# A change to a kernel

A Trainium2 kernel in raw Bass. Each change is traced through the code before it is run; then its result is given, and at the end why.

## The inputs

From the reference program:

~~~python
kernel_name = 'mk_conv_seq_d4_conv_nchw512_r2_ae8121'
~~~

The reference program's inputs, by name, type and shape:

~~~text
x: float32 [8, 256, 32, 32]
L0_conv_gn_scale: float32 [256]
L0_conv_gn_bias: float32 [256]
L0_conv_qkv_w: float32 [768, 256]
L0_conv_qkv_b: float32 [768]
L0_conv_proj_w: float32 [256, 256]
L0_conv_proj_b: float32 [256]
L1_conv_Wa: float32 [192, 256]
L1_conv_Wo: float32 [256, 128]
L1_conv_gamma: float32 [1]
L2_conv_gn_weight: float32 [256]
L2_conv_gn_bias: float32 [256]
L2_conv_qkv_weight: float32 [768, 256]
L2_conv_qkv_bias: float32 [768]
L2_conv_proj_weight: float32 [256, 256]
L2_conv_proj_bias: float32 [256]
L3_conv_gamma: float32 [256]
L3_conv_beta: float32 [256]
L3_conv_w_qkv: float32 [768, 256]
L3_conv_w_out: float32 [256, 256]
L3_conv_b_out: float32 [256]
~~~

## The kernel

This version passes the check below. Parts that the changes do not touch are left out, as marked.

~~~python
from contextlib import ExitStack
import concourse.bass as bass
from concourse import mybir
F32 = mybir.dt.float32
F32R = mybir.dt.float32r
BF16 = mybir.dt.bfloat16
ALU = mybir.AluOpType
ACT = mybir.ActivationFunctionType
AX_X = mybir.AxisListType.X
P = 128
B = 8
C = 256
N = 1024
T = C // P
HEADS = 8
DH = C // HEADS
HPT = P // DH
QW = 512
NQ = N // QW
KC = N // P
QT = QW // P
HC1 = 32
VC1 = C // 2
EPS = 1e-5
SCALE = float(DH) ** -0.5
SPLIT = 3 * DH
MAXROW = SPLIT
ROWS = MAXROW + 2 * HPT
SCORE_BANKS = 2
MAX_BANKS = 3
PROB_SLOTS = 4
POOLED = 7
LAST_PIECE = 28
ROW_SLOTS = 4
LAG = 2
STEPS = {1: KC // HPT, 2: KC, 3: KC}
MAXIMA = {1: QT * NQ, 2: HPT * QT * NQ, 3: HPT * QT * NQ}
COLS = {name: T * i for i, name in enumerate(
# ... lines 39 to 41 left out
CONST_COLS = 3 * P + T
def normalise(layer):
    return ([("stats", layer, t, i) for t in range(T) for i in range(NQ)]
            + [("norm", layer), ("side", layer, "mean"), ("affine", layer)])
def split_operand(layer, m):
    return [x for i in range(NQ) for x in (("side", layer, "qk", m, i), ("stack", layer, m, i))]
def side(layer, what, n):
    return [("side", layer, what, i) for i in range(n)]
def channel_attention(first):
    if first:
        return ([("load",)] + normalise(0) + [("side", 0, "rows")] + side(0, "turn", KC // 2))
    return ([("side", 0, "gram"), ("side", 0, "keys"), [("side", 0, "logits"), ("softmax0",)]]
            + [("side", 0, x) for x in ("attv", "attb", "projb", "mix")] + side(0, "out", T * NQ))
def before_layer1():
    return split_operand(1, 0) + side(1, "v", 2)
def after_layer1(rest=True):
    more = split_operand(2, 0) + split_operand(2, 1) + side(2, "v", KC // 2)
    return side(1, "out", T * NQ) + [("save",)] + normalise(2) + (more if rest else [])
def spread(first, last, pieces):
    return [(first + (last - first) * (2 * i + 1) // (2 * len(pieces)), x) for i, x in enumerate(pieces)]
def turn(opening, groups, closing=None):
    return opening, groups, closing
def group_sequence():
    end, after = LAST_PIECE, 13
    late2_qk = split_operand(2, 2) + split_operand(2, 3)
    out3 = side(3, "out", T * NQ) + [("store",)]
    late2 = [(2, 0, spread(0, after, late2_qk[:4]) + spread(after, end, late2_qk[4:] + out3))]
    late2_first = [(2, 0, spread(0, end, late2_qk))]
    def layer2(prior, following):
        a = (normalise(3) if prior else []) + [("reload",)] + (channel_attention(True) if following else [])
        q3 = split_operand(3, 0) + split_operand(3, 1) if prior else []
        v3 = side(3, "v", KC // 2) if prior else []
        c = channel_attention(False) if following else []
        return [(2, 1, spread(0, end, a)), (2, 2, spread(0, end, c[:3] + q3 + v3)), (2, 3, spread(0, end, c[3:]))]
    out2 = side(2, "out", T * NQ)
    layer1 = [(1, 0, []), (1, 1, [])]
    q3 = split_operand(3, 2) + split_operand(3, 3)
    early3 = [x for x in q3[:4] if x[0] == "side"]
    def gap(pieces):
        return (None, None, pieces)
    first = ([gap(channel_attention(True) + channel_attention(False) + before_layer1())] + layer1
             + [gap(after_layer1())] + late2_first)
    second = layer2(False, True) + [gap(out2 + before_layer1())] + layer1 + [gap(after_layer1())] + late2_first
    steady = (layer2(True, True)
              + [(3, 0, spread(0, 12, before_layer1()) + spread(after, end, out2), 14), (1, 0, []),
                 (1, 1, [(4, early3[0]), (6, early3[1])]),
                 (3, 1, spread(0, 12, [x for x in q3 if x not in early3]) + spread(after, end, after_layer1(False)), 15),
                 (3, 2, spread(0, end, split_operand(2, 0) + split_operand(2, 1) + side(2, "v", KC // 2))),
                 (3, 3, [])] + late2)
    rest3 = [(3, 1, []), (3, 2, []), (3, 3, []), gap(out3)]
    last2 = layer2(True, False) + [(3, 0, spread(0, after, q3[:4]) + spread(after, end, out2 + q3[4:]))] + rest3
    last3 = ([gap(normalise(3) + split_operand(3, 0) + split_operand(3, 1) + side(3, "v", KC // 2)),
              (3, 0, spread(0, end, q3))] + rest3)
    return [first, second, steady, last2, last3]
RUNS = [1, 1, B - 2, 1, 1]
STEADY = 2
def flat(pieces):
    return [x for piece in pieces for x in (piece if isinstance(piece, list) else [piece])]
def plans():
    out = []
    late = []
    divides = []
    def advance(plan, x):
        if x[0] == "values" and x[3] == 0:
            plan += divides
            divides.clear()
        plan.append(x)
        if x[0] == "finish":
            divides.extend(("divide",) + x[1:] + (i,) for i in range(QT))
    turns = group_sequence()
    for n, groups in enumerate(turns):
        plan = []
        for at, (layer, g, pieces, *first_max) in enumerate(groups):
            if layer is None:
                for x in late:
                    advance(plan, x)
                late = []
                plan += divides + flat(pieces)
                divides.clear()
                following = groups[at + 1] if at + 1 < len(groups) else (None, 0, [])
                if following[0] is not None:
                    plan += [("max", following[0], following[1], a) for a in range(MAXIMA[following[0]])]
                    plan += [("maxrow", following[0], following[1]), ("rowcopy", following[0], following[1])]
                continue
            if at + 1 < len(groups):
                following = groups[at + 1]
            else:
                following = turns[n + 1][0] if n + 1 < len(turns) else (None, 0, [])
            nxt = [("max", following[0], following[1], a) for a in range(MAXIMA[following[0]])] if following[0] else []
            slots = STEPS[layer] * 4
            first_max = first_max[0] if first_max else 0
            last_max = slots - ROW_SLOTS
            n_max = len(nxt)
            placed = 0
            pieces = sorted(pieces, key=lambda x: x[0])
            for s in range(STEPS[layer]):
                for j in range(4):
                    plan.append(("score", layer, g, s, j))
                    slot = 4 * s + j
                    due = n_max * max(0, min(slot, last_max) - first_max + 1) // (last_max - first_max + 1)
                    plan += nxt[placed:due]
                    placed = due
                    if divides:
                        plan.append(divides.pop(0))
                    if following[0] and slot == slots - ROW_SLOTS + 1:
                        plan.append(("maxrow", following[0], following[1]))
                    if following[0] and slot == slots - ROW_SLOTS + 2:
                        plan.append(("rowcopy", following[0], following[1]))
                    while pieces and pieces[0][0] <= 4 * s + j:
                        plan += flat([pieces.pop(0)[1]])
                late.append(("values", layer, g, s))
                if s == STEPS[layer] - 1:
                    plan += flat([x for _, x in pieces])
                    late.append(("finish", layer, g))
                while len([x for x in late if x[0] == "values"]) > LAG:
                    advance(plan, late.pop(0))
                    if late[0][0] == "finish":
                        advance(plan, late.pop(0))
        out.append(plan)
    assert not late
    return out
class Events:
    def __init__(self, all_plans, events_of, weight=lambda e: 1):
        self.rank, self.events, self.weight = [], [], weight
        for plan in all_plans:
            events = [x for e in plan for x in events_of(e)]
            self.events.append(events)
            rank, n = {}, 0
            for e in events:
                n += weight(e)
                rank[e] = n
            self.rank.append(rank)
        self.total = [sum(weight(e) for e in events) for events in self.events]
        self.start = [sum(self.total[j] * RUNS[j] for j in range(i)) for i in range(len(all_plans))]
        self.ahead = 0 if self.start[STEADY] else 1
    def number(self, turn, e):
        return self.start[turn.n] + self.events[turn.n].index(e)
    def events_before(self, turn, here):
        return sum(turn.place[e] < turn.place[here] for e in self.events[turn.n])
    def slot(self, turn, e):
        assert self.total[STEADY] % PROB_SLOTS == 0
        return self.number(turn, e) % PROB_SLOTS
class Turn:
    def __init__(self, eng, all_plans, n, used=()):
        self.eng, self.n, self.plan = eng, n, all_plans[n]
        self.place = {}
        for i, e in enumerate(self.plan):
            self.place[e] = i
        self.base, self.used = {}, set()
        if n == STEADY:
            name = eng.engine.name
            self.values = [eng.alloc_register(f"awaited{i}_{name}") for i in range(2)]
            for i, events in enumerate(used):
                self.base[events] = eng.alloc_register(f"before{i}_{name}")
                eng.reg_mov(self.base[events], events.start[n] + events.ahead)
    def value(self, events, more):
        if self.n != STEADY:
            return events.start[self.n] + events.ahead + more
        self.used.add(events)
        assert events in self.base, events.events[self.n][:3]
        if more == 0:
            return self.base[events]
        self.values.reverse()
        self.eng.reg_add(self.values[0], self.base[events], more)
        return self.values[0]
    def before(self, events):
        return self.value(events, 0)
    def after(self, events, e, less=0):
        return self.value(events, events.rank[self.n][e] - less)
    def until(self, events, here):
        n = sum(events.weight(e) for e in events.events[self.n] if self.place[e] < self.place[here])
        return self.value(events, n)
    def last(self, events, any_of, here, at=None):
        ranks = [events.rank[self.n][e] for e in any_of
                 if e in events.rank[self.n] and self.place[at or e] < self.place[here]]
        if ranks:
            return self.value(events, max(ranks))
        prior = [self.n - 1] + ([self.n] if self.n == STEADY else [])
        back = [events.total[i] - events.rank[i][e] for i in prior for e in any_of
                if i >= 0 and e in events.rank[i]]
        return self.value(events, -min(back)) if back else None
    def steps_back(self, starts, start, n):
        i = starts.events[self.n].index(start) - n
        if i >= 0:
            return starts.events[self.n][i]
        prior = [self.n - 1] + ([self.n] if self.n == STEADY else [])
        found = {starts.events[k][i] for k in prior if k >= 0}
        assert len(found) <= 1
        return found.pop() if found else None
    def end(self):
        assert self.used == set(self.base), [x.events[self.n][:2] for x in set(self.base) - self.used]
        for events, register in self.base.items():
            self.eng.reg_add(register, register, events.total[self.n])
def build(nc, x, wqk0T, wv0, wp0T, rows0, waT1, woT1, wqkv2T, wp2T, wqkv3T, wp3T, cols, consts, scratch, out):
    PLANS = plans()
    def when(test, weight=lambda e: 1):
        return Events(PLANS, lambda e: [e] if test(e) else [], weight)
    LOADS_X = when(lambda e: e[0] == "load", lambda e: 16)
    SAVES = when(lambda e: e[0] == "save", lambda e: 16)
    RELOADS = when(lambda e: e[0] == "reload", lambda e: 16)
    STORES = when(lambda e: e[0] == "store", lambda e: 16)
    SIDE = when(lambda e: e[0] in ("side", "maxrow"))
    MAXES = when(lambda e: e[0] == "max")
    SCORES = when(lambda e: e[0] == "score")
    VALUES = when(lambda e: e[0] == "values")
    GROUPS = when(lambda e: e[0] == "finish")
    MAXROWS = when(lambda e: e[0] == "maxrow")
    NORMS = when(lambda e: e[0] == "norm")
    SOFTMAX0 = when(lambda e: e[0] == "softmax0")
    PIECES = when(lambda e: e[0] == "side" and e[2] == "qk")
    STEP_STARTS = when(lambda e: e[0] == "score" and e[4] == 0)
    def adds(e):
        if e[0] != "values":
            return []
        _, layer, g, s = e
        tiles = range(HPT * s, HPT * (s + 1)) if layer == 1 else [s]
        return [("add", layer, g, a) for a in tiles if a and (layer == 1 or a < POOLED)]
    ADDS = Events(PLANS, adds)
    STACKED = [Events(PLANS, lambda e, s=s: [e] if e[0] == "stack" and e[-1] % 2 == s else [],
                      lambda e: 16 * (6 if e[1] == 1 else 3)) for s in range(2)]
    OWN = {"stats": 1, "norm": 2, "softmax0": 4, "maxrow": 2, "divide": 1}
    def own_steps(e):
        if e[0] == "affine":
            return 6 if e[1] == 0 else 3
        if e[0] == "side":
            return 1 if e[2] == "mean" else 0
        return OWN.get(e[0], 0)
    VSTEPS = when(own_steps, own_steps)
    ctx = ExitStack()
    with ctx:
        def sb(name, shape, dt=F32):
            return ctx.enter_context(nc.sbuf_tensor(name, shape, dt))
        def sem(name):
            return ctx.enter_context(nc.semaphore(name))
# ... lines 276 to 295 left out
        att = sb("att", [P, T, N])
        att1 = att[:, 1, :]
# ... lines 298 to 312 left out
        vT1 = products0[:, :, :, :].rearrange("p a t c -> p (a t c)").rearrange("p (k c) -> p k c", c=VC1)
        vT = {1: vT1, 2: vT2, 3: vT3}
# ... lines 315 to 323 left out
        Q = sb("Q", [P, HEADS, N], F32R)
        K = sb("K", [P, HEADS, N], F32R)
        Q1, K1 = Q[:, HPT, :], K[:, HPT, :]
        maxpart = sb("maxpart", [P, QT * HPT, NQ])
        negmax = sb("negmax", [P, QT * HPT])
        maxsplit = sb("maxsplit", [P, QT * HPT, 2], BF16)
        prob = [sb(f"prob{i}", [P, HPT, QW]) for i in range(PROB_SLOTS)]
        acc = sb("acc", [P, HPT, QW])
        rsum = sb("rsum", [P, QW])
        psum = ctx.enter_context(nc.psum_tensor("psum", [P, 8, QW], F32))
        score_bank = [psum[:, i, :] for i in range(SCORE_BANKS)]
        max_bank = [psum[:, SCORE_BANKS + i, :] for i in range(MAX_BANKS)]
        values_bank = psum[:, 5, :]
# ... lines 337 to 346 left out
        vstep = sem("vstep")
# ... lines 348 to 360 left out
        max_full = sem("max_full")
        max_free = sem("max_free")
        maxsplit_ready = sem("maxsplit_ready")
        score_full = sem("score_full")
        exp_done = sem("exp_done")
        prob_used = sem("prob_used")
        added = sem("added")
        values_done = sem("values_done")
        group_done = sem("group_done")
        turned = sem("turned")
        block = ctx.enter_context(nc.Block())
        SEMAPHORES = [
# ... lines 373 to 375 left out
            (stacked[0], STACKED[0]), (stacked[1], STACKED[1]), (l0_ready, SOFTMAX0), (l0_exp, SOFTMAX0),
            (l0T_ready, SOFTMAX0), (max_full, MAXES), (max_free, MAXES), (maxsplit_ready, MAXROWS),
            (score_full, SCORES), (exp_done, SCORES), (prob_used, VALUES), (added, ADDS), (values_done, GROUPS),
            (group_done, GROUPS)]
        def col(name, t=None):
            a = COLS[name]
            return cols_sb[:, a:a + T] if t is None else cols_sb[:, a + t:a + t + 1]
        def image(ap, b):
            return ap[b].rearrange("(t p) n -> p t n", p=P)
        LOADS = [(wqk0_sb, wqk0T), (wv0_sb, wv0), (wp_sb[0], wp0T), (wa1_sb, waT1), (wqkv_sb[2], wqkv2T),
                 (wp_sb[2], wp2T), (wqkv_sb[3], wqkv3T), (wp_sb[3], wp3T)]
        N_LOADS = len(LOADS) + 4
        def head_rows(j):
            return slice(DH * j, DH * (j + 1))
        def run(eng, program, used):
            for n in range(len(PLANS)):
                b = Turn(eng, PLANS, n, used)
                if n == STEADY:
                    with eng.Fori(n - 1, n - 1 + RUNS[n]) as number:
                        program(b, number)
                        b.end()
                else:
                    program(b, sum(RUNS[:n]) - 1)
        @block.sync
        def _(sp):
            for semaphore, events in SEMAPHORES:
                if events.ahead:
                    sp.sem_inc(semaphore, events.ahead)
            for dst, src in LOADS:
                sp.dma_start(dst[:, :, :], src.rearrange("(t p) o -> p t o", p=P)).then_inc(loaded, 16)
            sp.dma_start(wo1_sb[:, :], woT1).then_inc(loaded, 16)
            sp.dma_start(rows0_sb[:, :], rows0).then_inc(loaded, 16)
            sp.dma_start(cols_sb[:, :], cols).then_inc(loaded, 16)
            sp.dma_start(const_sb[:, :], consts).then_inc(loaded, 16)
            def program(b, number):
                for e in b.plan:
                    if e[0] == "load":
                        done = b.last(NORMS, [("norm", 2)], e)
                        if done is not None:
                            sp.wait_ge(h_ready, done)
                        sp.dma_start(xa[:, :, :], image(x, number + 1)).then_inc(x_loaded, 16)
                    elif e[0] == "save":
                        sp.wait_ge(side_free, b.after(SIDE, ("side", 1, "out", T * NQ - 1)))
                        sp.dma_start(image(scratch, number + 1), xa[:, :, :]).then_inc(saved, 16)
                    elif e[0] == "reload":
                        done = b.last(NORMS, [("norm", 3)], e)
                        if done is not None:
                            sp.wait_ge(h_ready, done)
                        sp.wait_ge(saved, b.last(SAVES, [("save",)], e))
                        sp.dma_start(xb[:, :, :], image(scratch, number)).then_inc(reloaded, 16)
                    elif e[0] == "stack":
                        _, layer, m, i = e
                        t, s, part = m // 2, m % 2, slice(i * QW, (i + 1) * QW)
                        low = b.after(PIECES, ("side", layer, "qk", m, i))
                        users = [(2, T * NQ - 1)] if layer == 1 else [(user, NQ * t + NQ - 1) for user in (2, 3)]
                        if layer != 1 and t == T - 1:
                            users.append((1, NQ - 1))
                        used = b.last(SCORES, [("score", user, g, STEPS[user] - 1, 3) for user, g in users], e)
                        if used is not None:
                            sp.wait_ge(score_full, used)
                        sp.wait_ge(lo_ready, low)
                        if layer == 1:
                            q, k = slice(0, HC1), slice(HC1, 2 * HC1)
                            for dst, r, src in ((Q1, 0, hi[i][q]), (Q1, 1, hi[i][q]), (Q1, 2, lo[i][q]),
                                                (K1, 0, hi[i][k]), (K1, 1, lo[i][k]), (K1, 2, hi[i][k])):
                                sp.dma_start(dst[DH * r:DH * (r + 1), part].bitcast(F32),
                                             src.bitcast(F32)).then_inc(stacked[i], 16)
                        else:
                            dst = (Q, K)[s]
                            for r, src in enumerate((hi[i], hi[i], lo[i]) if s == 0 else (hi[i], lo[i], hi[i])):
                                sp.dma_start(dst[DH * r:DH * (r + 1), HPT * t:HPT * (t + 1), part].bitcast(F32),
                                             src[:, :].bitcast(F32)).then_inc(stacked[i], 16)
                    elif e[0] == "store":
                        sp.wait_ge(side_free, b.after(SIDE, ("side", 3, "out", T * NQ - 1)))
                        sp.dma_start(image(out, number - 1), hb[:, :, :]).then_inc(stored, 16)
            run(sp, program, [NORMS, SIDE, SCORES, PIECES, SAVES])
            sp.wait_ge(stored, STORES.ahead + 16 * B)
        @block.gpsimd
        def _(pool):
            pool.memset(K[MAXROW:ROWS, :, :].bitcast(F32), 0.0).then_inc(kones, 1)
            for j in range(HPT):
                for t in range(T):
                    pool.wait_ge(kones, 1 + 2 * (T * j + t))
                    pool.memset(K[MAXROW:MAXROW + 2 * j + 2, HPT * t + j, :].bitcast(F32), 1.0).then_inc(kones, 1)
                    pool.wait_ge(kones, 2 + 2 * (T * j + t))
                    pool.memset(K[MAXROW:MAXROW + max(2 * j, 1), HPT * t + j, :].bitcast(F32),
                                0.0 if j else 1.0).then_inc(kones, 1)
            pool.wait_ge(set_up, 4)
            def program(b, number):
                for e in b.plan:
                    if e[0] == "affine":
                        pool.wait_ge(var_ready, b.after(NORMS, ("norm", e[1])))
                        pool.tensor_tensor(rstd[:, :], gvar[:, :], half_power[:, :], ALU.pow).then_inc(rstd_ready, 1)
                    elif e[0] == "values":
                        _, layer, g, s = e
                        slot, before = prob[VALUES.slot(b, e)], prob[VALUES.slot(b, e) - 1]
                        for add in adds(e):
                            a = add[3]
                            j = a % HPT if layer == 1 else HPT - 1
                            pool.wait_ge(exp_done, b.last(SCORES, [("score", layer, g, s, j)], e))
                            if layer == 1:
                                total, this, first = acc[:, 0, :], slot[:, j, :], slot[:, 0, :]
                            else:
                                total, this, first = acc[:, :, :], slot[:, :, :], before[:, :, :]
                            if a == 1:
                                pool.wait_ge(values_done, b.until(GROUPS, e))
                            else:
                                pool.wait_ge(added, b.after(ADDS, add, 1))
                            pool.tensor_tensor(total, first if a == 1 else total, this, ALU.add).then_inc(added, 1)
            run(pool, program, [NORMS, SCORES, GROUPS, ADDS])
        @block.scalar
        def _(act):
            act.wait_ge(loaded, 16 * N_LOADS)
            act.activation(ident_bf[:, :], const_sb[:, IDENT:IDENT + P], ACT.Identity).then_inc(set_up, 1)
            def program(b, number):
                for e in b.plan:
# ... lines 492 to 534 left out
                    elif e[0] == "softmax0":
                        act.wait_ge(l0_ready, b.after(SOFTMAX0, e))
                        act.activation(l0[:, :, :], l0[:, :, :], ACT.Exp, scale=SCALE).then_inc(l0_exp, 1)
                    elif e[0] in ("maxrow", "rowcopy"):
                        _, layer, g = e
                        if e[0] == "maxrow":
                            act.wait_ge(side_full, b.after(SIDE, e))
                        if layer == 1:
                            if e[0] == "rowcopy":
# ... lines 544 to 549 left out
                                           side_bank[MAXROW:ROWS, :].unsqueeze(1).broadcast_to([2 * HPT, half, QW]))
                            if e[0] == "rowcopy":
                                ins.then_inc(side_free, 1)
                    elif e[0] == "score":
                        _, layer, g, s, j = e
                        start = ("score", layer, g, s, 0)
                        if j == 0:
                            lead = STEP_STARTS.start[b.n] - VALUES.start[b.n]
                            used = lead + STEP_STARTS.events[b.n].index(start) + 1 - PROB_SLOTS
                            if VALUES.start[b.n] + used > 0:
                                act.wait_ge(prob_used, b.value(VALUES, used))
                            old = b.steps_back(STEP_STARTS, start, PROB_SLOTS)
                            if old is not None:
                                _, old_layer, old_g, old_s, _ = old
                                a = HPT * old_s + HPT - 1 if old_layer == 1 else max(1, old_s)
                                if old_layer == 1 or old_s < POOLED:
                                    at = ("values", old_layer, old_g, old_s if old_layer == 1 else a)
                                    act.wait_ge(added, b.last(ADDS, [("add", old_layer, old_g, a)], e, at))
                        act.wait_ge(score_full, b.after(SCORES, e))
                        act.activation(prob[STEP_STARTS.slot(b, start)][:, j, :],
                                       score_bank[(SCORES.rank[b.n][e] - 1) % SCORE_BANKS], ACT.Exp,
                                       scale=1.0 if layer == 1 else SCALE).then_inc(exp_done, 1)
            run(act, program, [NORMS, STORES, SIDE, STACKED[0], STACKED[1], SOFTMAX0, SCORES, VALUES, ADDS])
        @block.vector
        def _(dve):
            dve.wait_ge(loaded, 16 * N_LOADS)
# ... lines 576 to 580 left out
            def program(b, number):
                for e in b.plan:
                    steps = [0]
                    def own(ins):
                        steps[0] += 1
                        ins.then_inc(vstep, 1)
                        dve.wait_ge(vstep, b.after(VSTEPS, e, own_steps(e) - steps[0]))
# ... lines 588 to 631 left out
                    elif e[0] == "side":
# ... lines 633 to 660 left out
                        elif what == "out":
# ... lines 662 to 679 left out
                            if i == T * NQ - 1:
                                dve.wait_ge(side_free, b.after(SIDE, e))
                    elif e[0] == "max":
                        _, layer, g, a = e
                        dve.wait_ge(max_full, b.after(MAXES, e))
                        bank = max_bank[(MAXES.rank[b.n][e] - 1) % MAX_BANKS]
                        dve.tensor_reduce(maxpart[:, a // NQ, a % NQ:a % NQ + 1], bank, AX_X,
                                          ALU.max).then_inc(max_free, 1)
                    elif e[0] == "maxrow":
                        _, layer, g = e
                        n = MAXIMA[layer] // NQ
                        dve.wait_ge(max_free, b.after(MAXES, ("max", layer, g, MAXIMA[layer] - 1)))
                        own(dve.tensor_reduce(negmax[:, 0:n], maxpart[:, 0:n, :], AX_X, ALU.max, negate=True))
                        rows = b.last(SIDE, [x for plan in PLANS for x in plan if x[0] == "maxrow"], e)
                        if rows is not None:
                            dve.wait_ge(side_free, rows)
                        own(dve.tensor_copy(maxsplit[:, 0:n, 0], negmax[:, 0:n]))
                        dve.tensor_tensor(maxsplit[:, 0:n, 1], negmax[:, 0:n], maxsplit[:, 0:n, 0],
                                          ALU.subtract).then_inc(maxsplit_ready, 1)
                    elif e[0] == "divide":
                        _, layer, g, i = e
                        if i == 0:
                            dve.wait_ge(values_done, b.last(GROUPS, [("finish", layer, g)], e))
                        part = slice(i * P, (i + 1) * P)
                        own(dve.reciprocal(rsum[:, part], sums_bank[:, part]))
                        dst = att1 if layer == 1 else att[:, g // NQ, :]
                        ins = dve.tensor_tensor(dst[:, (g % NQ) * QW + i * P:(g % NQ) * QW + (i + 1) * P],
                                                values_bank[:, part], rsum[:, part], ALU.mult)
                        if i == QT - 1:
                            ins.then_inc(group_done, 1)
                    assert steps[0] == own_steps(e), (e, steps)
            run(dve, program, [LOADS_X, VSTEPS, NORMS, SIDE, SOFTMAX0, PIECES, RELOADS, MAXES, GROUPS])
        @block.tensor
        def _(pe):
# ... lines 714 to 723 left out
            def program(b, number):
                for e in b.plan:
# ... lines 726 to 865 left out
                    elif e[0] == "score":
                        _, layer, g, s, j = e
                        r = SCORES.rank[b.n][e]
                        if r > SCORE_BANKS:
                            pe.wait_ge(exp_done, b.after(SCORES, e, SCORE_BANKS))
                        elif SCORES.start[b.n]:
                            pe.wait_ge(exp_done, b.before(SCORES))
                        if s == 0 and j == 0:
                            pe.wait_ge(side_free, b.last(SIDE, [("maxrow", layer, g)], e))
                        if layer == 1:
                            kt = HPT * s + j
# ... lines 877 to 880 left out
                            right = Q[0:ROWS, HPT * t + j, qc * QW:(qc + 1) * QW]
                        pe.matmul(score_bank[(r - 1) % SCORE_BANKS], left, right,
                                  start=True, stop=True).then_inc(score_full, 1)
                    elif e[0] == "values":
                        _, layer, g, s = e
                        slot = prob[VALUES.slot(b, e)]
                        if s == 0 and GROUPS.start[b.n] + GROUPS.events_before(b, e):
                            pe.wait_ge(group_done, b.until(GROUPS, e))
                        pe.wait_ge(exp_done, b.last(SCORES, [("score", layer, g, s, 3)], e))
                        if layer == 1:
                            for j in range(HPT):
                                kt = HPT * s + j
                                ins = pe.matmul(values_bank, vT1[:, kt, :], slot[:, j, :],
                                                start=(kt == 0), stop=(kt == KC - 1))
                        else:
                            for j in range(HPT):
                                head = HPT * (g // NQ) + j
                                ins = pe.matmul(values_bank[head_rows(j), :], vT[layer][:, s, head * DH:(head + 1) * DH],
                                                slot[:, j, :], start=(s == 0), stop=(s == KC - 1),
                                                tile_position=(0, DH * j))
                            if s >= POOLED:
                                for j in range(HPT):
                                    ins = pe.matmul(sums_bank[head_rows(j), :], ones[:, 0:DH], slot[:, j, :],
                                                    start=(s == POOLED), stop=False, tile_position=(0, DH * j))
                        ins.then_inc(prob_used, 1)
                    elif e[0] == "finish":
                        _, layer, g = e
                        add = ("add", layer, g, (KC if layer == 1 else POOLED) - 1)
                        at = ("values", layer, g, STEPS[1] - 1 if layer == 1 else POOLED - 1)
                        pe.wait_ge(added, b.last(ADDS, [add], e, at))
                        if layer == 1:
                            ins = pe.matmul(sums_bank, ones[:, :], acc[:, 0, :], start=True, stop=True)
                        else:
                            for j in range(HPT):
                                ins = pe.matmul(sums_bank[head_rows(j), :], ones[:, 0:DH], acc[:, j, :],
                                                start=(POOLED == KC), stop=True, tile_position=(0, DH * j))
                        ins.then_inc(values_done, 1)
            run(pe, program, [SIDE, NORMS, SOFTMAX0, GROUPS, MAXES, STACKED[0], STACKED[1], MAXROWS, SCORES, ADDS])
def kernel(**inputs):
# ... lines 920 to 923 left out
    def column(v):
        return v.reshape(T, P).T
    def beside(v):
        return v.reshape(T, HPT, DH, -1).transpose(0, 2, 1, 3).reshape(v.shape)
    def qkv(w):
        return np.concatenate([beside(w[:C]), beside(w[C:2 * C]), w[2 * C:]]).T
# ... lines 930 to 936 left out
        for at, width in ((MEAN8, C // 32), (MEAN32, C // 8)):
# ... lines 938 to 949 left out
    args = {k: nc.dram_tensor(f"in_{k}", v.shape, F32, kind="ExternalInput").ap() for k, v in arrays.items()}
    scratch = nc.dram_tensor("scratch", (B, C, N), F32, kind="Internal").ap()
    out = nc.dram_tensor("out_0", (B, C, N), F32, kind="ExternalOutput").ap()
# ... lines 953 to 956 left out
~~~

## The check

Each version is built for the chip and then run in the instruction-level simulator with its race detector on. The run must end, and the outputs must be finite and agree with the reference within bounds. A version can fail by a data race, a semaphore race, a deadlock, NaN or inf, wrong values, a read of memory that it has not written, or a refusal by the build. The simulator fills memory that was never written with NaN and refuses most reads of bytes that still belong to an earlier tile.

## Change 1, to the kernel above

~~~diff
--- before.py
+++ after.py
@@ -30,9 +30,10 @@
 MAX_BANKS = 3
 PROB_SLOTS = 4
 POOLED = 7
+AFTER_FINISH = 17
 LAST_PIECE = 28
-ROW_SLOTS = 4
-LAG = 2
+ROW_SLOTS = 3
+LAG = 2 * HPT
 STEPS = {1: KC // HPT, 2: KC, 3: KC}
 MAXIMA = {1: QT * NQ, 2: HPT * QT * NQ, 3: HPT * QT * NQ}
 COLS = {name: T * i for i, name in enumerate(
@@ -49,7 +50,7 @@
     return [("side", layer, what, i) for i in range(n)]
 def channel_attention(first):
     if first:
-        return ([("load",)] + normalise(0) + [("side", 0, "rows")] + side(0, "turn", KC // 2))
+        return (normalise(0) + [("side", 0, "rows")] + side(0, "turn", KC // 2))
     return ([("side", 0, "gram"), ("side", 0, "keys"), [("side", 0, "logits"), ("softmax0",)]]
             + [("side", 0, x) for x in ("attv", "attb", "projb", "mix")] + side(0, "out", T * NQ))
 def before_layer1():
@@ -59,16 +60,16 @@
     return side(1, "out", T * NQ) + [("save",)] + normalise(2) + (more if rest else [])
 def spread(first, last, pieces):
     return [(first + (last - first) * (2 * i + 1) // (2 * len(pieces)), x) for i, x in enumerate(pieces)]
-def turn(opening, groups, closing=None):
-    return opening, groups, closing
 def group_sequence():
-    end, after = LAST_PIECE, 13
+    after = AFTER_FINISH
+    end = LAST_PIECE
     late2_qk = split_operand(2, 2) + split_operand(2, 3)
     out3 = side(3, "out", T * NQ) + [("store",)]
     late2 = [(2, 0, spread(0, after, late2_qk[:4]) + spread(after, end, late2_qk[4:] + out3))]
     late2_first = [(2, 0, spread(0, end, late2_qk))]
     def layer2(prior, following):
-        a = (normalise(3) if prior else []) + [("reload",)] + (channel_attention(True) if following else [])
+        a = (([("load",)] if following else []) + (normalise(3) if prior else []) + [("reload",)]
+             + (channel_attention(True) if following else []))
         q3 = split_operand(3, 0) + split_operand(3, 1) if prior else []
         v3 = side(3, "v", KC // 2) if prior else []
         c = channel_attention(False) if following else []
@@ -77,16 +78,21 @@
     layer1 = [(1, 0, []), (1, 1, [])]
     q3 = split_operand(3, 2) + split_operand(3, 3)
     early3 = [x for x in q3[:4] if x[0] == "side"]
+    out1 = after_layer1(False)
     def gap(pieces):
         return (None, None, pieces)
-    first = ([gap(channel_attention(True) + channel_attention(False) + before_layer1())] + layer1
+    first = ([gap([("load",)] + channel_attention(True) + channel_attention(False) + before_layer1())] + layer1
              + [gap(after_layer1())] + late2_first)
     second = layer2(False, True) + [gap(out2 + before_layer1())] + layer1 + [gap(after_layer1())] + late2_first
     steady = (layer2(True, True)
-              + [(3, 0, spread(0, 12, before_layer1()) + spread(after, end, out2), 14), (1, 0, []),
-                 (1, 1, [(4, early3[0]), (6, early3[1])]),
-                 (3, 1, spread(0, 12, [x for x in q3 if x not in early3]) + spread(after, end, after_layer1(False)), 15),
-                 (3, 2, spread(0, end, split_operand(2, 0) + split_operand(2, 1) + side(2, "v", KC // 2))),
+              + [(3, 0, spread(0, 12, before_layer1()) + spread(after, end, out2),
+                  [(3, 1, 12, 0, 12), (1, 0, 8, 14, 21), (1, 0, None, 22, 22), (1, 1, 8, 23, 29)]),
+                 (1, 0, [], [(1, 1, None, 2, 2), (3, 1, 10, 0, 7)]),
+                 (1, 1, [(1, early3[0]), (4, early3[1])], [(3, 1, 10, 0, 4), (3, 1, None, 6, 6)]),
+                 (3, 1, spread(0, 12, [x for x in q3 if x not in early3]) + spread(after, end, out1[:-1]),
+                  [(3, 2, 32, 15, 28), (3, 2, None, 30, 30)]),
+                 (3, 2, [(0, out1[-1])]
+                  + spread(3, end, split_operand(2, 0) + split_operand(2, 1) + side(2, "v", KC // 2))),
                  (3, 3, [])] + late2)
     rest3 = [(3, 1, []), (3, 2, []), (3, 3, []), gap(out3)]
     last2 = layer2(True, False) + [(3, 0, spread(0, after, q3[:4]) + spread(after, end, out2 + q3[4:]))] + rest3
@@ -101,64 +107,59 @@
     out = []
     late = []
     divides = []
-    def advance(plan, x):
-        if x[0] == "values" and x[3] == 0:
-            plan += divides
-            divides.clear()
+    def advance(plan):
+        x = late.pop(0)
         plan.append(x)
-        if x[0] == "finish":
-            divides.extend(("divide",) + x[1:] + (i,) for i in range(QT))
+        if x[0] == "values" and x[3] == STEPS[x[1]] - 1:
+            plan += [("finish",) + x[1:3], ("evacuate",) + x[1:3]]
+            divides.extend(("divide",) + x[1:3] + (i,) for i in range(QT))
     turns = group_sequence()
     for n, groups in enumerate(turns):
         plan = []
-        for at, (layer, g, pieces, *first_max) in enumerate(groups):
+        sought = {}
+        def seek(layer, g, count):
+            first = sought.get((layer, g), 0)
+            sought[layer, g] = first + count
+            return [("max", layer, g, a) for a in range(first, first + count)]
+        for at, (layer, g, pieces, *maxima) in enumerate(groups):
+            following = groups[at + 1] if at + 1 < len(groups) else turns[n + 1][0] if n + 1 < len(turns) else (None,)
             if layer is None:
-                for x in late:
-                    advance(plan, x)
-                late = []
+                while late:
+                    advance(plan)
                 plan += divides + flat(pieces)
                 divides.clear()
-                following = groups[at + 1] if at + 1 < len(groups) else (None, 0, [])
-                if following[0] is not None:
-                    plan += [("max", following[0], following[1], a) for a in range(MAXIMA[following[0]])]
-                    plan += [("maxrow", following[0], following[1]), ("rowcopy", following[0], following[1])]
+                if following[0] is not None and at + 1 < len(groups):
+                    plan += seek(*following[:2], MAXIMA[following[0]])
+                    plan += [("maxrow",) + following[:2], ("rowcopy",) + following[:2]]
                 continue
-            if at + 1 < len(groups):
-                following = groups[at + 1]
-            else:
-                following = turns[n + 1][0] if n + 1 < len(turns) else (None, 0, [])
-            nxt = [("max", following[0], following[1], a) for a in range(MAXIMA[following[0]])] if following[0] else []
-            slots = STEPS[layer] * 4
-            first_max = first_max[0] if first_max else 0
-            last_max = slots - ROW_SLOTS
-            n_max = len(nxt)
-            placed = 0
+            slots = STEPS[layer] * HPT
+            if maxima:
+                maxima = maxima[0]
+            elif following[0] is not None:
+                maxima = [following[:2] + (MAXIMA[following[0]], 0, slots - ROW_SLOTS - 1),
+                          following[:2] + (None, slots - 2, slots - 2)]
             pieces = sorted(pieces, key=lambda x: x[0])
-            for s in range(STEPS[layer]):
-                for j in range(4):
-                    plan.append(("score", layer, g, s, j))
-                    slot = 4 * s + j
-                    due = n_max * max(0, min(slot, last_max) - first_max + 1) // (last_max - first_max + 1)
-                    plan += nxt[placed:due]
-                    placed = due
-                    if divides:
-                        plan.append(divides.pop(0))
-                    if following[0] and slot == slots - ROW_SLOTS + 1:
-                        plan.append(("maxrow", following[0], following[1]))
-                    if following[0] and slot == slots - ROW_SLOTS + 2:
-                        plan.append(("rowcopy", following[0], following[1]))
-                    while pieces and pieces[0][0] <= 4 * s + j:
-                        plan += flat([pieces.pop(0)[1]])
-                late.append(("values", layer, g, s))
-                if s == STEPS[layer] - 1:
-                    plan += flat([x for _, x in pieces])
-                    late.append(("finish", layer, g))
-                while len([x for x in late if x[0] == "values"]) > LAG:
-                    advance(plan, late.pop(0))
-                    if late[0][0] == "finish":
-                        advance(plan, late.pop(0))
+            for slot in range(slots):
+                s, j = slot // HPT, slot % HPT
+                plan.append(("score", layer, g, s, j))
+                late.append(("values", layer, g, s) if j == HPT - 1 else ("value", layer, g, s, j))
+                for to_layer, to_g, count, low, high in maxima:
+                    if count is None:
+                        rowcopy_at = low if to_layer == 1 else low + 1
+                        plan += [(x, to_layer, to_g) for x, y in (("maxrow", low), ("rowcopy", rowcopy_at)) if slot == y]
+                    elif low <= slot <= high:
+                        due = [count * (x - low) // (high - low + 1) for x in (slot, slot + 1)]
+                        plan += seek(to_layer, to_g, due[1] - due[0])
+                if divides and slot % 2 == 0:
+                    plan.append(divides.pop(0))
+                while pieces and (pieces[0][0] <= slot or slot == slots - 1):
+                    plan += flat([pieces.pop(0)[1]])
+                while len(late) > LAG:
+                    advance(plan)
+        for i, x in enumerate(plan):
+            assert x[0] != "maxrow" or "side" not in [y[0] for y in plan[i:plan.index(("rowcopy",) + x[1:])]]
         out.append(plan)
-    assert not late
+    assert not late and not divides
     return out
 class Events:
     def __init__(self, all_plans, events_of, weight=lambda e: 1):
@@ -324,7 +325,8 @@
         Q = sb("Q", [P, HEADS, N], F32R)
         K = sb("K", [P, HEADS, N], F32R)
         Q1, K1 = Q[:, HPT, :], K[:, HPT, :]
-        maxpart = sb("maxpart", [P, QT * HPT, NQ])
+        maxpart = {layer: sb(f"maxpart{layer}", [P, QT * HPT, NQ]) for layer in (1, 2)}
+        maxpart[3] = maxpart[2]
         negmax = sb("negmax", [P, QT * HPT])
         maxsplit = sb("maxsplit", [P, QT * HPT, 2], BF16)
         prob = [sb(f"prob{i}", [P, HPT, QW]) for i in range(PROB_SLOTS)]
@@ -366,6 +368,7 @@
         prob_used = sem("prob_used")
         added = sem("added")
         values_done = sem("values_done")
+        evacuated = sem("evacuated")
         group_done = sem("group_done")
         turned = sem("turned")
         block = ctx.enter_context(nc.Block())
@@ -376,7 +379,7 @@
             (stacked[0], STACKED[0]), (stacked[1], STACKED[1]), (l0_ready, SOFTMAX0), (l0_exp, SOFTMAX0),
             (l0T_ready, SOFTMAX0), (max_full, MAXES), (max_free, MAXES), (maxsplit_ready, MAXROWS),
             (score_full, SCORES), (exp_done, SCORES), (prob_used, VALUES), (added, ADDS), (values_done, GROUPS),
-            (group_done, GROUPS)]
+            (evacuated, GROUPS), (group_done, GROUPS)]
         def col(name, t=None):
             a = COLS[name]
             return cols_sb[:, a:a + T] if t is None else cols_sb[:, a + t:a + t + 1]
@@ -550,6 +553,11 @@
                                            side_bank[MAXROW:ROWS, :].unsqueeze(1).broadcast_to([2 * HPT, half, QW]))
                             if e[0] == "rowcopy":
                                 ins.then_inc(side_free, 1)
+                    elif e[0] == "evacuate":
+                        _, layer, g = e
+                        act.wait_ge(values_done, b.after(GROUPS, ("finish", layer, g)))
+                        dst = att1 if layer == 1 else att[:, g // NQ, :]
+                        act.copy(dst[:, (g % NQ) * QW:(g % NQ + 1) * QW], values_bank).then_inc(evacuated, 1)
                     elif e[0] == "score":
                         _, layer, g, s, j = e
                         start = ("score", layer, g, s, 0)
@@ -569,7 +577,7 @@
                         act.activation(prob[STEP_STARTS.slot(b, start)][:, j, :],
                                        score_bank[(SCORES.rank[b.n][e] - 1) % SCORE_BANKS], ACT.Exp,
                                        scale=1.0 if layer == 1 else SCALE).then_inc(exp_done, 1)
-            run(act, program, [NORMS, STORES, SIDE, STACKED[0], STACKED[1], SOFTMAX0, SCORES, VALUES, ADDS])
+            run(act, program, [GROUPS, NORMS, STORES, SIDE, STACKED[0], STACKED[1], SOFTMAX0, SCORES, VALUES, ADDS])
         @block.vector
         def _(dve):
             dve.wait_ge(loaded, 16 * N_LOADS)
@@ -683,13 +691,13 @@
                         _, layer, g, a = e
                         dve.wait_ge(max_full, b.after(MAXES, e))
                         bank = max_bank[(MAXES.rank[b.n][e] - 1) % MAX_BANKS]
-                        dve.tensor_reduce(maxpart[:, a // NQ, a % NQ:a % NQ + 1], bank, AX_X,
+                        dve.tensor_reduce(maxpart[layer][:, a // NQ, a % NQ:a % NQ + 1], bank, AX_X,
                                           ALU.max).then_inc(max_free, 1)
                     elif e[0] == "maxrow":
                         _, layer, g = e
                         n = MAXIMA[layer] // NQ
                         dve.wait_ge(max_free, b.after(MAXES, ("max", layer, g, MAXIMA[layer] - 1)))
-                        own(dve.tensor_reduce(negmax[:, 0:n], maxpart[:, 0:n, :], AX_X, ALU.max, negate=True))
+                        own(dve.tensor_reduce(negmax[:, 0:n], maxpart[layer][:, 0:n, :], AX_X, ALU.max, negate=True))
                         rows = b.last(SIDE, [x for plan in PLANS for x in plan if x[0] == "maxrow"], e)
                         if rows is not None:
                             dve.wait_ge(side_free, rows)
@@ -698,13 +706,12 @@
                                           ALU.subtract).then_inc(maxsplit_ready, 1)
                     elif e[0] == "divide":
                         _, layer, g, i = e
+                        part = slice(i * P, (i + 1) * P)
+                        dst = (att1 if layer == 1 else att[:, g // NQ, :])[:, (g % NQ) * QW:(g % NQ + 1) * QW]
                         if i == 0:
-                            dve.wait_ge(values_done, b.last(GROUPS, [("finish", layer, g)], e))
-                        part = slice(i * P, (i + 1) * P)
+                            dve.wait_ge(evacuated, b.last(GROUPS, [("finish", layer, g)], e))
                         own(dve.reciprocal(rsum[:, part], sums_bank[:, part]))
-                        dst = att1 if layer == 1 else att[:, g // NQ, :]
-                        ins = dve.tensor_tensor(dst[:, (g % NQ) * QW + i * P:(g % NQ) * QW + (i + 1) * P],
-                                                values_bank[:, part], rsum[:, part], ALU.mult)
+                        ins = dve.tensor_tensor(dst[:, part], dst[:, part], rsum[:, part], ALU.mult)
                         if i == QT - 1:
                             ins.then_inc(group_done, 1)
                     assert steps[0] == own_steps(e), (e, steps)
@@ -881,33 +888,37 @@
                             right = Q[0:ROWS, HPT * t + j, qc * QW:(qc + 1) * QW]
                         pe.matmul(score_bank[(r - 1) % SCORE_BANKS], left, right,
                                   start=True, stop=True).then_inc(score_full, 1)
-                    elif e[0] == "values":
-                        _, layer, g, s = e
-                        slot = prob[VALUES.slot(b, e)]
-                        if s == 0 and GROUPS.start[b.n] + GROUPS.events_before(b, e):
-                            pe.wait_ge(group_done, b.until(GROUPS, e))
-                        pe.wait_ge(exp_done, b.last(SCORES, [("score", layer, g, s, 3)], e))
+                    elif e[0] in ("value", "values"):
+                        layer, g, s = e[1:4]
+                        j = e[4] if e[0] == "value" else HPT - 1
+                        slot = prob[VALUES.slot(b, ("values", layer, g, s))]
+                        if s == 0 and j == 0 and GROUPS.start[b.n] + GROUPS.events_before(b, e):
+                            pe.wait_ge(evacuated, b.until(GROUPS, e))
+                        pe.wait_ge(exp_done, b.last(SCORES, [("score", layer, g, s, j)], e))
                         if layer == 1:
-                            for j in range(HPT):
-                                kt = HPT * s + j
-                                ins = pe.matmul(values_bank, vT1[:, kt, :], slot[:, j, :],
-                                                start=(kt == 0), stop=(kt == KC - 1))
+                            kt = HPT * s + j
+                            ins = pe.matmul(values_bank, vT1[:, kt, :], slot[:, j, :],
+                                            start=(kt == 0), stop=(kt == KC - 1))
                         else:
-                            for j in range(HPT):
-                                head = HPT * (g // NQ) + j
-                                ins = pe.matmul(values_bank[head_rows(j), :], vT[layer][:, s, head * DH:(head + 1) * DH],
-                                                slot[:, j, :], start=(s == 0), stop=(s == KC - 1),
-                                                tile_position=(0, DH * j))
-                            if s >= POOLED:
+                            head = HPT * (g // NQ) + j
+                            ins = pe.matmul(values_bank[head_rows(j), :], vT[layer][:, s, head * DH:(head + 1) * DH],
+                                            slot[:, j, :], start=(s == 0), stop=(s == KC - 1),
+                                            tile_position=(0, DH * j))
+                        if e[0] == "values":
+                            if layer != 1 and s >= POOLED:
+                                if s == POOLED and GROUPS.start[b.n] + GROUPS.events_before(b, e):
+                                    pe.wait_ge(group_done, b.until(GROUPS, e))
                                 for j in range(HPT):
                                     ins = pe.matmul(sums_bank[head_rows(j), :], ones[:, 0:DH], slot[:, j, :],
                                                     start=(s == POOLED), stop=False, tile_position=(0, DH * j))
-                        ins.then_inc(prob_used, 1)
+                            ins.then_inc(prob_used, 1)
                     elif e[0] == "finish":
                         _, layer, g = e
                         add = ("add", layer, g, (KC if layer == 1 else POOLED) - 1)
                         at = ("values", layer, g, STEPS[1] - 1 if layer == 1 else POOLED - 1)
                         pe.wait_ge(added, b.last(ADDS, [add], e, at))
+                        if (layer == 1 or POOLED == KC) and GROUPS.start[b.n] + GROUPS.events_before(b, e):
+                            pe.wait_ge(group_done, b.until(GROUPS, e))
                         if layer == 1:
                             ins = pe.matmul(sums_bank, ones[:, :], acc[:, 0, :], start=True, stop=True)
                         else:
~~~

### Trace

1. The diff, hunk by hunk.
 - Constants: `ROW_SLOTS` 4 to 3, `LAG` 2 to 8 (now counted in slots), new `AFTER_FINISH = 17`.
 - `channel_attention(True)` loses `("load",)`. `layer2` puts it at the head of its list and `first` puts it in its gap. Touches `xa`.
 - Steady sequence: explicit maxima lists for (3,0), (1,0), (1,1), (3,1). The last piece of `out1` (`affine`) moves into (3,2).
 - `plans()`: per-slot `value`/`values`, `finish` plus new `evacuate` after the last values, divides on even slots.
 - `maxpart` is split: one tensor for layer 1, one for layers 2 and 3.
 - New semaphore `evacuated`, counted by `GROUPS`. ACT copies `values_bank` to `att`; `GROUPS` joins ACT's list.
 - Divide now works in place on `att`.
 - PE: waits on `evacuated` for the values bank and on `group_done` for the sums bank.

2. Lag and prob slots. `while len(late) > LAG` keeps 8 items, which is two whole steps. Each group has 8 or 32 slots, so at a plan's end `late` starts at j=0, and `VALUES.slot(b, ("values", ...))` finds its event in the same plan as the j=0..2 parts. When score step k is appended, steps k-2 and k-1 remain, so step k-4 and the add at step k-3 are already planned. `prob_used` and `added` therefore wait on earlier events. Steady has 32+32+4 = 68 values, a multiple of 4. Closed.

3. Maxima counts. (3,1) gets 12 in (3,0), 10 in (1,0) and 10 in (1,1): 32 = `MAXIMA[3]`. (1,0) gets 8 at slots 14..21 with its maxrow at 22; (1,1) gets 8 at 23..29 with its maxrow at slot 2 of (1,0). Do the partial (3,1) maxima get overwritten? Layer 1 writes `maxpart[1]`, and no other layer 2 or 3 group runs maxima before (3,1)'s maxrow at slot 6 of (1,1). Each maxrow waits on `max_free` for its last max. Closed by the split tensor.

4. Operands of early maxima. `before_layer1()` has 6 pieces at slots 1,3,5,7,9,11 of (3,0), before slot 14. (3,2) reads heads 4..7, whose stacks are at slots 1..11 of (3,1), before slot 15. (3,1) reads heads 0..3, stacked in (2,2). The PE's own stacked waits are left out and unchanged.

5. `side_bank` between maxrow and rowcopy. Layer 1 places both in the same slot; the others are one slot apart at 30/31 or 6/7. Pieces stop below slot 28, early3 sits at 1 and 4, and leftovers at the last slot follow the rowcopy. The new assert confirms it. `affine` now lies after a maxrow that follows `mean`; its body is left out, so no finding rests on it.

6. Values bank. ACT: `act.wait_ge(values_done, ...)`, then copy, then inc `evacuated`. PE at s=0, j=0 waits `evacuated` for all finishes earlier in the plan. The copy reads PSUM on ACT and writes fp32 SBUF, which the Trainium skill's PSUM page allows. PE cannot write the bank during the copy. Closed.

7. Sums bank. Finish of (2,3) falls at slot 7 of (3,0); its divides fall at 8,10,12,14. Layers 2 and 3 write sums at s=7, where `group_done` is awaited. Layer 1 writes at finish and waits too. In steady, (3,0)'s finish is at slot 7 of (1,0), its divides at slots 0,2,4,6 of (1,1), and (1,0)'s finish at slot 7 of (1,1).

 In a gap, finish (1,1) is planned before the divides of (1,0). Does that cycle? PE waits for DVE; DVE's divide of (1,0) waits only for `evacuated` of (1,0), already issued by ACT before its (1,1) copy. No cycle.

8. `att` reuse. ACT writes `att` where DVE used to. Readers include the PE's `out` matmuls. `out2` is at slots 18 and later of (3,0), and (3,0)'s finish comes later on the PE, so `values_done` follows those reads. `out1` is in (3,1), before (3,2)'s finish. `out3` in (2,0) precedes that group's finish in the next turn. DVE's divide waits on `evacuated` before reading. Closed.

9. The moved load. Old order on the sync queue in `layer2`: `normalise(3)`, `reload`, then `load` as the first piece of `channel_attention(True)`. `reload` contains `sp.wait_ge(saved, b.last(SAVES, [("save",)], e))`, so the issuing engine had seen the save complete before it issued the load. New order: `[("load",)]` first, then `normalise(3)`, then `reload`.

 Which bytes? `save` is `sp.dma_start(image(scratch, number + 1), xa[:, :, :]).then_inc(saved, 16)`: it reads all of `xa`. `load` is `sp.dma_start(xa[:, :, :], image(x, number + 1))`: it writes all of `xa`. It is a write after a read on the same buffer.

10. Does another wait order them? In the second turn, the save is in `first`'s gap. The load then waits only `h_ready` for norm 2. That counts layer 2 normalisation, which follows `out1`, not the save's completion; the save itself starts after `side_free` of the last `out1`. Between them the sync engine runs stacks, waiting on `score_full` and `lo_ready`.

 Could a hidden line on another engine wait `saved` and pass it on? In the steady turn any such count needs `SAVES` in the engine's list (`assert events in self.base`), and only the sync list has it: pool, act, dve and pe lack it. So in the steady loop only `reload`, now later, waits on `saved`.

11. Does the queue order them? Both DMAs issue from the sync engine. The Trainium skill's DMA page says two DMAs through the same engine are not ordered, nothing orders DMAs across the 16 engines, and the completion semaphore is the author's ordering. It does grant that, within one queue of one SDMA engine, an earlier descriptor has finished reading when a later one completes. That narrows the real hazard, but the page does not state it as an order between the whole save and the load's writes. The save will normally be long finished, so values would stay right; an order-based race detector has no edge to find, unless it credits the queue itself.

12. Remaining places. `reload` still waits both `h_ready` and `saved` before reading scratch. `maxpart1` adds 128 bytes per partition. `evacuated` is in `SEMAPHORES`, so its ahead count matches.

13. Weighing. The bank, lag and maxima changes close. The load of `xa` has lost the `saved` wait that reload gave it, first in the second turn and again in every steady trip. A data race on `xa` between the save's read and the load's write is the forecast; a pass remains possible if same-queue DMAs count as ordered.

Verdict before the run: it fails with a data race (chance of passing: 35 in 100).

### Result

The version passed the check.

## Why change 1 passed

A near version failed with a data race:

~~~text
RaceCondition: Single-core race (core 0)
READ(maxpart1) without proper synchronization with prior op WRITE(maxpart1) which is DVE instruction #649, but this READ is only synchronized with DVE instructions through #648.
Prior Instruction I-5723 : DVE TensorReduce wait:S[max_full]>=R[DVE_awaited0_DVE] out=[dt.float32@maxpart1_set:[[32, 128], [1, 1]]] in=[dt.float32@psum_set+2048:[[4096, 128], [1, 512]]] op=AluOpType.max axis=AxisListType.X  update:S[max_free]++1
[cut]
~~~

From that version to this one:

~~~diff
--- before.py
+++ after.py
@@ -87,7 +87,7 @@
     steady = (layer2(True, True)
               + [(3, 0, spread(0, 12, before_layer1()) + spread(after, end, out2),
-                  [(3, 1, 12, 0, 12), (1, 0, 8, 14, 21), (1, 0, None, 24, 24), (1, 1, 8, 22, 29)]),
+                  [(3, 1, 12, 0, 12), (1, 0, 8, 14, 21), (1, 0, None, 22, 22), (1, 1, 8, 23, 29)]),
                  (1, 0, [], [(1, 1, None, 2, 2), (3, 1, 10, 0, 7)]),
-                 (1, 1, [(3, early3[0]), (6, early3[1])], [(3, 1, 10, 0, 4), (3, 1, None, 6, 6)]),
+                 (1, 1, [(1, early3[0]), (4, early3[1])], [(3, 1, 10, 0, 4), (3, 1, None, 6, 6)]),
                  (3, 1, spread(0, 12, [x for x in q3 if x not in early3]) + spread(after, end, out1[:-1]),
                   [(3, 2, 32, 15, 28), (3, 2, None, 30, 30)]),
@@ -146,6 +146,6 @@
                 for to_layer, to_g, count, low, high in maxima:
                     if count is None:
-                        if slot in (low, low + 1):
-                            plan.append((("maxrow", "rowcopy")[slot - low], to_layer, to_g))
+                        rowcopy_at = low if to_layer == 1 else low + 1
+                        plan += [(x, to_layer, to_g) for x, y in (("maxrow", low), ("rowcopy", rowcopy_at)) if slot == y]
                     elif low <= slot <= high:
                         due = [count * (x - low) // (high - low + 1) for x in (slot, slot + 1)]
@@ -157,4 +157,6 @@
                 while len(late) > LAG:
                     advance(plan)
+        for i, x in enumerate(plan):
+            assert x[0] != "maxrow" or "side" not in [y[0] for y in plan[i:plan.index(("rowcopy",) + x[1:])]]
         out.append(plan)
     assert not late and not divides
~~~

The place that could most easily break is `maxpart[1]`, shared by (1,0) and (1,1). In this version (1,0)'s eight maxima fill slots 14 to 21 of (3,0), `(1, 0, None, 22, 22)` puts its maxrow at slot 22, and `(1, 1, 8, 23, 29)` starts the next writes at 23. The maxrow waits on `max_free` for (1,0)'s last maximum, and `own(...)` waits for its reduce before a (1,1) maximum can overwrite the tensor.

The near version had maxrow at 24 and (1,1) maxima from 22, so two, one each at slots 22 and 23, came between. Its message fits: the read of `maxpart1` is synchronized only through #648, while the write it names, #649, is likely (1,1)'s first maximum. #648 need not be (1,0)'s last maximum, since an `out2` piece follows that maximum in slot 21. The rule, from code and message, is that the waits before a DVE read, or an explicit drain, must cover every earlier DVE write to the bytes it reads. In program order that write also replaces a (1,0) value before it is read.

The moved `load` passed too; the run does not show which edge the detector credited. Likely chain: stacks issued after the save, their `stacked` waits ahead of the PE's (2,0) maxima, later qk pieces, then `sp.wait_ge(lo_ready, low)` before the load. The PE's waits are not printed.

On a chip. No chip run of this version is shown, and a pass in the simulator leaves that open.

The trace in hindsight. Steps 10 and 11 went wrong. Step 10 noted that "the sync engine runs stacks, waiting on `score_full` and `lo_ready`", then assumed only a direct wait on `saved` could order save and load. The printed plan puts layer 2 stacks after the save, (2,0) maxima after those, then the (2,2) and (2,3) qk pieces and their stacks, all before the load; that chain should have been followed. The DMA page says each semaphore increment lands only after every earlier write from that SDMA engine, across its queues, so completed stacks on 16 engines can vouch for the save. Step 11 quoted only the weaker part and concluded that there was "no edge to find", unless the detector credits the queue itself. The forecast in step 13 rested on these two steps.

Step 3 listed 22 and 23 but tested only the partial (3,1) maxima against overwriting. It credited the split tensor, which does nothing between (1,0) and (1,1); their slot order does.

To carry over. When maxima for two groups are scheduled early into one tensor, check that the first group's maxrow precedes every write of the second. When a direct DMA wait is removed, follow the later same-queue DMAs and the waits on their results before calling it a race.
